# A change to a kernel

A Trainium2 kernel in raw Bass for eight cores. Each change is traced through the code before it is run; then its result is given, and at the end why.

## The inputs

From the reference program:

~~~python
kernel_name = 'mk_vit_tower_cls_d2_tok_img512_r4_559c61'
~~~

The reference program's inputs, by name, type and shape, before any split over the cores:

~~~text
x: float32 [8, 32, 32, 29]
cls_tok: float32 [1, 1, 128]
L0_tok_W: float32 [29, 128]
L0_attn_Wq: float32 [128, 512]
L0_attn_Wk: float32 [128, 512]
L0_attn_Wv: float32 [128, 1024]
L0_attn_Wo: float32 [1024, 128]
L0_attn_bo: float32 [128]
L0_attn_gamma: float32 [128]
L0_attn_beta: float32 [128]
L0_ffn_W_q: float32 [128, 1024]
L0_ffn_keys: float32 [8, 64, 2, 64]
L0_ffn_down_embed: float32 [16384, 128]
L0_ffn_up_embed: float32 [16384, 128]
L1_attn_kernel: float32 [3, 128, 128]
L1_ffn_r_w1: float32 [128, 32]
L1_ffn_r_b1: float32 [32]
L1_ffn_r_w2: float32 [32, 3]
L1_ffn_r_b2: float32 [3]
L1_ffn_wq0: float32 [128, 128]
L1_ffn_wk0: float32 [128, 128]
L1_ffn_wv0: float32 [128, 128]
L1_ffn_wo0: float32 [128, 128]
L1_ffn_wq1: float32 [128, 128]
L1_ffn_wk1: float32 [128, 64]
L1_ffn_wv1: float32 [128, 64]
L1_ffn_wo1: float32 [128, 128]
L1_ffn_wq2: float32 [128, 128]
L1_ffn_wk2: float32 [128, 16]
L1_ffn_wv2: float32 [128, 16]
L1_ffn_wo2: float32 [128, 128]
~~~

## The kernel

This version passes the check below. Parts that the changes do not touch are left out, as marked.

~~~python
import math
from contextlib import ExitStack
import numpy as np
import concourse.bass as bass
from concourse import mybir
FP32 = mybir.dt.float32
I32 = mybir.dt.int32
FR = mybir.dt.float32r
ALU = mybir.AluOpType
ACT = mybir.ActivationFunctionType
AX = mybir.AxisListType.X
CORES = 8
IMAGES = 2
SEQ = 1025
F = 29
D = 128
# ... lines 17 to 21 left out
T = 114
NT = 9
SP = T * NT
CH = 342
NC = SP // CH
LAST = SEQ - (NT - 1) * T
BANK = 512
RUN = [TOPK // (i + 1) for i in range(TOPK)]
START = [sum(RUN[:i]) for i in range(TOPK)]
NCAND = sum(RUN)
SINGLES = next(i for i in range(TOPK) if RUN[i] == 1)
REMOVED = -3.0e38
UNITS = H0 * NT
# ... lines 35 to 53 left out
def look_steps(slot):
    found = []
    for t in range(NT):
        a, b = sim_slot(2 * t), sim_slot(2 * t + 1)
        after = sim_slot(2 * t + 3) + 4 if t + 1 < NT else b + 9
        at = [a + 1, a + 1, a + 2, b + 1, b + 1, b + 2, b + 3, b + 3, b + 4, b + 4, b + 6, after]
        found += [(t, step) for step, where in enumerate(at) if where == slot]
# ... lines 61 to 96 left out
        after = maxima(stage + 1) if stage + 1 < STAGES2 else []
# ... lines 98 to 133 left out
def vit_kernel(nc, x, cls_tok, W, Wq, Wk, Wv, Wo, bo, gamma, beta, W_q, keys, down, up, qkv,
               r_w1, r_b1, r_w2, r_b2, wq, wk, wv, wo, pe, out):
    ctx = ExitStack()
    with ctx:
# ... lines 138 to 141 left out
        ps = ctx.enter_context(nc.psum_tensor("ps", [128, 8 * BANK], FP32))
# ... lines 143 to 150 left out
        ones1 = sb("ones1", [1, 128])
# ... lines 152 to 176 left out
        chosen = sb("chosen", [128, 3 * D + 2 * H1 * 4 * K1])
        w_sel = chosen[:, 0:3 * D]
        w_thrice = chosen[:, 3 * D:].rearrange("p (n h r c) -> p n h r c", n=2, h=H1, r=4)
        xnT_look = chosen[:, 0:SP]
        look_qT = chosen[:, 0:NE_HEADS * 2 * DKEY]
# ... lines 182 to 185 left out
        xn = sb("xn", [T, NT, D])
        xnT = sb("xnT", [D, SP])
        y = sb("y", [T, NT, D])
        stats = sb("stats", [T, NT, 6])
        mv = sb("mv", [T, NT, 2])
        rst = sb("rst", [T, 4, NT])
        mv_h = sb("mv_h", [T, NT, 2])
        rst_h = sb("rst_h", [T, 1, NT])
        mv_y = sb("mv_y", [T, NT, 2])
        rst_y = sb("rst_y", [T, 1, NT])
        rings = sb("rings", [T, 6, SP])
        ring = rings[:, 0:3, :]
        mring = rings[:, 3:6, :]
        xinT = ring[0:F, 0, :]
        small = sb("small", [128, 64])
        token_sums = sb("token_sums", [128, 2, 3])
        rowmax = sb("rowmax", [T, UNITS])
        rowsum = sb("rowsum", [T, UNITS])
        rrec = sb("rrec", [T, UNITS])
        stage = sb("stage", [128, 2048])
        oT = sb("oT", [D, 2, CH])
        WIDE = 17424
        arena_words = WIDE + 2 * NT * CH + 4 + 560
        arena = nc.lookup_mloc(sb("arena", [128, arena_words])).addr
        def place(name, word, shape, dt=FP32):
            word = (word + 7) // 8 * 8
            words = (math.prod(shape[1:]) + 7) // 8 * 8
            assert word + words <= arena_words
            return nc.alloc_sbuf_tensor_at(name, shape, dt, offset=arena + 4 * word), word + words
        big, o = place("big", 0, [128, WIDE])
        q_high, o = place("q_high", 0, [128, 2, SP], FR)
        q_rest, o = place("q_rest", o, [128, 2, SP], FR)
        k_both, o = place("k_both", o, [128, 2, SP], FR)
        kq_rest, o = place("kq_rest", o, [128, SP], FR)
        kq_high = nc.alloc_sbuf_tensor_at("kq_high", [128, SP], FR, offset=nc.lookup_mloc(base_).addr)
        w_vT = chosen[:, 0:H0 * D].rearrange("p (h n) -> p h n", h=H0)
        at_v = o
        v_high, o = place("v_high", o, [T, 2, NT, D], FR)
        v_whole, _ = place("v_whole", at_v, [T, 2, NT, D])
        v_rest, o = place("v_rest", o, [T, 2, NT, D], FR)
        at_pt = o
        pt_high, o = place("pt_high", o, [T, 2, NT * CH], FR)
        pt_whole, _ = place("pt_whole", at_pt, [T, 2, NT * CH])
# ... lines 229 to 235 stand in the diff
        o = 0
        v2 = big[0:T, o:o + NT * 256].rearrange("p (t h c) -> p t h c", t=NT, h=H1)
        o += NT * 256
# ... lines 239 to 245 stand in the diff
        head_rows = (slice(0, 64), slice(64, T))
        k4, o = place("k4", o, [128, 4, SP], FR)
        free_later = o
        qk_high, o = place("qk_high", o, [128, 2, SP], FR)
        mpad, o = place("mpad", o, [T, 4, NT, 128])
        prob_second, o = place("prob_second", free_later, [T, 4, NE_HEADS, NCAND])
        top = sb("top", [T, 2, 2, NE_HEADS, TOPK])
        sims = sb("sims", [T, 2, NE_HEADS * NKEYS])
        cand = stage[0:T, 0:2 * NE_HEADS * NCAND].rearrange("p (r h c) -> p r h c", r=2, h=NE_HEADS)
        left = stage[0:T, 2 * NE_HEADS * NCAND:4 * NE_HEADS * NCAND].rearrange("p (r h c) -> p r h c", r=2, h=NE_HEADS)
        best = sb("best", [T, 2, NE_HEADS, TOPK])
        look_sum = sb("look_sum", [T, 2, NE_HEADS])
        look_over = sb("look_over", [T, 2, NE_HEADS])
        wexp = sb("wexp", [T, NT, NCAND])
        hexp = sb("hexp", [T, NT, NCAND])
        wexpT = stage[0:NCAND, 0:SP]
        def prob_of(n):
            return (prob_first if n < NT else prob_second)[:, n % 4, :, :]
        max_high = sb("max_high", [T, UNITS], FR)
        loaded = signal("loaded")
        cls_loaded = signal("cls_loaded")
        xin_zero = signal("xin_zero")
        pool_setup = signal("pool_setup")
        dve_setup = signal("dve_setup")
        setup_ps = signal("setup_ps")
        setup_sb = signal("setup_sb")
        tok_w_loaded = signal("tok_w_loaded")
        late_loaded = signal("late_loaded")
        x_loaded = signal("x_loaded")
        stored = signal("stored")
        xT_ps = signal("xT_ps")
        xT_ready = signal("xT_ready")
        tok_ready = signal("tok_ready")
        tok_read = signal("tok_read")
        STAGES = ("first", "lookup", "second", "argmin", "last")
        xn_ready = [signal(f"xn_ready_{stage_}") for stage_ in STAGES]
        xnT_ps = [signal(f"xnT_ps_{stage_}") for stage_ in STAGES]
        xnT_ready = [signal(f"xnT_ready_{stage_}") for stage_ in STAGES]
        job_ps = signal("job_ps")
        high_done = signal("high_done")
        rest_done = signal("rest_done")
        moved = signal("moved")
# ... lines 288 to 306 left out
        wsum_ready = signal("wsum_ready")
        wnorm_ready = signal("wnorm_ready")
# ... lines 309 to 330 left out
        o1_ps = signal("o1_ps")
# ... lines 332 to 358 left out
        pads_zero = signal("pads_zero")
# ... lines 360 to 371 left out
        def _(sp):
# ... lines 373 to 375 left out
            def load_image(b):
# ... lines 377 to 380 left out
                sp.dma_start(xin[0:LAST, NT - 1, :], xb[T * (NT - 1) - 1:SEQ - 1, :]).then_inc(x_loaded, 16)
# ... lines 382 to 435 left out
            def finish():
# ... lines 437 to 441 left out
                sp.dma_start(out[T * (NT - 1):SEQ, :], y[0:LAST, NT - 1, :]).then_inc(stored, 16)
# ... lines 443 to 447 left out
        def _(pool):
# ... lines 449 to 452 left out
            nc.gpsimd.memset(ones1[:], 1.0)
            nc.gpsimd.memset(mring[:, :, SEQ:SP], 0.0).then_inc(pool_setup, 1)
# ... lines 455 to 468 left out
            def link(ins):
                done[0] += 1
                ins.then_inc(pool_seq, 1)
                pool.wait_ge(pool_seq, done[0])
            def candidates(n):
                pool.wait_ge(top_ready, 2 * n + 2)
                sums, logits = cand[:, n % 2, :, :], prob_of(n)
                sx, sy = top[:, n % 2, 0, :, :], top[:, n % 2, 1, :, :]
                for i in range(SINGLES):
                    w = RUN[i]
                    nc.gpsimd.tensor_tensor(sums[:, :, START[i]:START[i] + w],
                                            sx[:, :, i:i + 1].broadcast_to([T, NE_HEADS, w]),
                                            sy[:, :, 0:w], ALU.add)
                w = TOPK - SINGLES
                nc.gpsimd.tensor_tensor(sums[:, :, START[SINGLES]:NCAND], sx[:, :, SINGLES:TOPK],
                                        sy[:, :, 0:1].broadcast_to([T, NE_HEADS, w]),
                                        ALU.add).then_inc(cand_ready, 1)
                pool.wait_ge(cand_ready, n + 1)
                nc.gpsimd.tensor_tensor(logits, sums, sums[:, :, 0:1].broadcast_to([T, NE_HEADS, NCAND]),
                                        ALU.subtract).then_inc(logit_ready, 1)
            def weigh(n):
                pool.wait_ge(marked, n + 1)
                pool.wait_ge(cexp_done, n + 1)
                marks_, w = left[:, n % 2, :, :], prob_of(n)
                link(nc.gpsimd.tensor_scalar(marks_, marks_, REMOVED, None, ALU.is_equal))
                nc.gpsimd.tensor_tensor(w, w, marks_, ALU.mult).then_inc(weighed, 1)
            def normalise_weights(n):
                pool.wait_ge(wsum_ready, n + 1)
                w = prob_of(n)
                over = look_over[:, n % 2, :].rearrange("p (g a) -> p g a", a=1)
                nc.gpsimd.tensor_tensor(w, w, over.broadcast_to([T, NE_HEADS, NCAND]),
                                        ALU.mult).then_inc(wnorm_ready, 1)
            def first_lookup():
                for t in range(NT + 1):
                    if t < NT:
                        candidates(t)
                    if t >= 1:
                        normalise_weights(t - 1)
                    if t < NT:
                        weigh(t)
            def second_lookup():
                for t in range(NT, 2 * NT + 2):
                    if t < 2 * NT:
                        candidates(t)
                    if NT <= t - 1 < 2 * NT:
# ... lines 514 to 535 stand in the diff
            def copy(dst, src):
                return nc.scalar.activation(dst, src, ACT.Copy)
            def normed_T(k, dst, first):
                act.wait_ge(xnT_ps[k], 1)
                copy(dst[:].rearrange("p (c w) -> p c w", c=NC), banks(first, 3, D, CH)).then_inc(xnT_ready[k], 1)
            def summed_T(k, n):
                act.wait_ge(xnT_ps[k], 1)
                last_ = CH * (NC - 1)
                nc.scalar.activation(xnT[:, 0:last_].rearrange("p (c w) -> p c w", c=NC - 1), banks(0, NC - 1, D, CH),
                                     ACT.Copy, accum_out=token_sums[:, n, 0:1]).then_inc(xnT_ready[k], 1)
                nc.scalar.activation(xnT[:, last_:SEQ], ps[:, (NC - 1) * BANK:(NC - 1) * BANK + SEQ - last_],
                                     ACT.Copy, accum_out=token_sums[:, n, 1:2])
                copy(xnT[:, SEQ:SP], ps[:, (NC - 1) * BANK + SEQ - last_:(NC - 1) * BANK + CH]).then_inc(xnT_ready[k], 1)
            def patches(n):
                act.wait_ge(xT_ps, n)
                copy(xinT.rearrange("p (c w) -> p c w", c=NC), banks(0, 3, F, CH)).then_inc(xT_ready, 1)
            def sims_out(n):
                act.wait_ge(sim_ps, n + 1)
                if n >= 2:
                    act.wait_ge(top_ready, n - 1)
                copy(sims[:, n % 2, :], ps[0:T, 7 * BANK:8 * BANK]).then_inc(sim_sb, 1)
            def look_exp(n):
                act.wait_ge(logit_ready, n + 1)
                nc.scalar.activation(prob_of(n), prob_of(n), ACT.Exp).then_inc(cexp_done, 1)
            def look_hidden(n):
                act.wait_ge(hexp_ps, n)
                copy(hexp[:], ps[0:T, 7 * BANK:7 * BANK + NT * NCAND].rearrange(
                    "p (t c) -> p t c", t=NT)).then_inc(hidden_sb, 1)
            def weights_T(n):
                act.wait_ge(wexpT_ps, n)
                copy(wexpT.rearrange("p (c w) -> p c w", c=NC), banks(3, 3, NCAND, CH)).then_inc(wexpT_sb, 1)
            def stream():
                def high_part(i):
                    _, _, kind, head, c = JOBS[i]
                    if kind == "o":
                        return
                    if kind == "m":
                        act.wait_ge(fuse_ps, c + 1)
                        dst = (w_vT[:], w_vo[:])[c // 2][:, 4 * (c % 2):4 * (c % 2) + 4, :]
                        bank = ps[:, job_bank(i) * BANK:(job_bank(i) + 1) * BANK]
                        copy(dst.rearrange("p h n -> p (h n)"), bank).then_inc(fuse_sb, 1)
                        return
                    if kind == "s":
# ... lines 579 to 604 left out
                for s in range(STREAM + 10):
# ... lines 606 to 614 left out
                    if 0 <= u < STREAM:
                        act.wait_ge(masked, u + 1)
                        nc.scalar.activation(mring[:, u % 3, 0:SEQ], mring[:, u % 3, 0:SEQ], ACT.Exp,
                                             bias=rowmax[:, u % UNITS:u % UNITS + 1], scale=-1.0,
                                             accum_out=rowsum[:, u % UNITS:u % UNITS + 1]).then_inc(prob_ready, 1)
                    c = (s - 8) // 3
                    if (s - 8) % 3 == 0 and 0 <= c < ALL_CHUNKS:
                        act.wait_ge(pv_done, c + 1)
                        if c >= 2:
                            act.wait_ge(oproj_done, c - 1)
                        copy(oT[:, c % 2, :], ps[:, 6 * BANK:6 * BANK + CH]).then_inc(oT_ready, 1)
                    for i in jobs_at(s, 1):
                        high_part(i)
                    u = s - 2
                    if 0 <= u < STREAM:
                        c, j = u // 3, u % 3
                        act.wait_ge(probT_ps, u + 1)
                        if j == 0 and c >= 2:
                            act.wait_ge(pv_done, c - 1)
                        dst = pt_whole if u // NT in WHOLE_HEADS else pt_high
                        dst = dst[:, c % 2, :].rearrange("p (i k q) -> p i k q", i=NC, k=3)
                        copy(dst[:, :, :, T * j:T * (j + 1)],
                             banks(3, 3, T, CH).rearrange("p i (k q) -> p i k q", k=3)).then_inc(probT_high, 1)
                    for i in jobs_at(s, 2):
                        high_part(i)
                    for t in look_exps(s):
                        look_exp(t)
            def second_projections():
                normed_T(2, xnT, 0)
                act.wait_ge(q1_ps, 1)
                nc.scalar.activation(q1T.rearrange("p (c w) -> p c w", c=NC), banks(0, 3, D, CH),
                                     ACT.Copy, scale=0.125).then_inc(q1_act, 1)
                act.wait_ge(q1_ps, 2)
                copy(k1T.rearrange("p (c w) -> p c w", c=NC), banks(3, 3, D, CH)).then_inc(k1_ready, 1)
                act.wait_ge(q1_ps, 3)
                copy(v1.rearrange("p (c j) d -> p c (j d)", c=NC), banks(0, 3, T, 3 * D)).then_inc(q1_act, 1)
            def look_and_attend():
                sims_out(LOOKS)
                sims_out(LOOKS + 1)
                for s in range(NT + 1):
                    u = s - 1
                    if 0 <= u:
                        act.wait_ge(p1T_ps, u + 1)
                        if u >= 2:
                            act.wait_ge(o1_ps, u - 1)
                        copy(pt1[:, u % 2, :, :].rearrange("p (i k) q -> p i (k q)", i=NC),
                             banks(3, 3, T, CH)).then_inc(p1T_sb, 1)
                    if s < NT:
# ... lines 663 to 669 stand in the diff
                        sims_out(LOOKS + 2 * s + 2)
                        sims_out(LOOKS + 2 * s + 3)
                    if s == HIDDEN_STEP:
                        look_hidden(2)
                    if 0 <= u:
                        look_exp(NT + u)
            def routed_setup():
                summed_T(4, 1)
                act.wait_ge(route_in, 1)
                nc.scalar.activation(small[0:1, 16:19], small[0:1, 13:16], ACT.Exp,
                                     accum_out=small[0:1, 19:20]).then_inc(route_exp, 1)
                for i, (kind, g, c) in enumerate(BUILDS):
                    act.wait_ge(build_ps, i + 1)
                    if i >= 2 * NC:
                        act.wait_ge(build_read, i - 2 * NC + 1)
                    dst = qk_high[:, "qk".index(kind), CH * c:CH * (c + 1)]
                    src = ps[:, i % BUILD_BANKS * BANK:i % BUILD_BANKS * BANK + CH]
                    if kind == "q":
                        copy(dst, src).then_inc(build_high, 1)
                    else:
                        nc.scalar.activation(dst, src, ACT.Identity, bias=mark[:, 2:3],
                                             scale=1.0).then_inc(build_high, 1)
            def result_chunk(gc):
                g, c = gc // NC, gc % NC
                act.wait_ge(pv3_quad, (gc + 1) * NT)
                copy(o2T[:, g, CH * c:CH * (c + 1)], ps[:, 4 * BANK:4 * BANK + CH]).then_inc(o3_sb, 1)
            def routed_attention():
                for m in range(QUADS + 1):
                    if m < QUADS:
                        kk = LAST if m % NT == NT - 1 else T
                        for n in (2 * m, 2 * m + 1):
                            act.wait_ge(s3_ps, n + 1)
                            if n >= 4:
                                act.wait_ge(pv3_quad, n // 2 - 1)
                            nc.scalar.activation(p2[0:kk, n % 4, :, :], banks(2 * (n % 2), 2, kk, CH),
                                                 ACT.Exp).then_inc(p3_ready, 1)
                    if m > 0 and m % NT == 0:
                        result_chunk(m // NT - 1)
            def load(dst, src):
                NLOAD[0] += 16
                act.dma_start(dst, src).then_inc(loaded, 16)
            load(w_vo[:], Wv.rearrange("m (h d) -> m h d", h=H0))
            load(bo_t[:], bass.AP(bo.tensor, 0, [[0, T], [1, D]]))
            load(w_o0[:], Wo.rearrange("(h d) n -> d h n", h=H0))
            patches(1)
            patches(2)
            normed_T(0, xnT, 3)
            stream()
            act.wait_ge(hidden_sb, 1)
            nc.scalar.activation(hexp[:], hexp[:], ACT.Gelu).then_inc(gelu_done, 1)
            weights_T(1)
            second_projections()
            normed_T(1, xnT_look, 0)
            look_and_attend()
            act.wait_ge(hidden_sb, 2)
            nc.scalar.activation(hexp[:], hexp[:], ACT.Gelu).then_inc(gelu_done, 1)
            weights_T(2)
# ... lines 727 to 732 stand in the diff
        def _(dve):
            dve.wait_ge(pool_setup, 2)
            nc.vector.tensor_copy(rank[:], rank_i[:])
            nc.vector.reduce_max(mark[:], marks[:].rearrange("p n j c -> p n (j c)"),
                                 axis=AX).then_inc(dve_setup, 1)
            dve.wait_ge(dve_setup, 1)
            nc.vector.tensor_scalar(q_sign[:], mark[:, 0:1], -1.0, None, ALU.mult)
            nc.vector.tensor_tensor(k_sign[:], mark[:, 2:3], mark[:, 1:2], ALU.subtract).then_inc(dve_setup, 1)
            dve.wait_ge(dve_setup, 2)
            done = [0]
            def link(ins):
                done[0] += 1
                ins.then_inc(dve_seq, 1)
                dve.wait_ge(dve_seq, done[0])
            def stats_of(src):
                for t in range(NT):
                    last = nc.vector.bn_stats(stats[:, t, :], src[:, t, :])
                link(last)
            RSTD_STEPS = 12
            def rstd_step(step, eps):
                r, a, c, v = (rst[:, i, :] for i in range(4))
                if step == 0:
                    for t in range(NT):
                        last = nc.vector.bn_aggr(mv[:, t, :], stats[:, t, :])
                    link(last)
                elif step == 1:
                    link(nc.vector.tensor_scalar_add(v, mv[:, :, 1], eps))
                elif step == 2:
                    link(nc.vector.tensor_scalar(r.bitcast(I32), v.bitcast(I32), -0.5, 1597463007.0,
                                                 ALU.mult, ALU.add))
                elif step % 3 == 0:
                    link(nc.vector.tensor_tensor(a, r, r, ALU.mult))
                elif step % 3 == 1:
                    link(nc.vector.scalar_tensor_tensor(c, a, -0.5, v, ALU.mult, ALU.mult))
                else:
                    link(nc.vector.scalar_tensor_tensor(r, c, 1.5, r, ALU.add, ALU.mult))
            def rstd(eps):
                for step in range(RSTD_STEPS):
                    rstd_step(step, eps)
            def rstd_of(src, eps):
                stats_of(src)
                rstd(eps)
            def normalise(dst, src, first=0, end=NT):
# ... lines 776 to 783 left out
            def row_max(first, dst):
                return nc.vector.tensor_reduce(dst, ps[0:T, first:first + SEQ], axis=AX, op=ALU.max, negate=True)
# ... lines 786 to 821 left out
            def stream():
                dve.wait_ge(loaded, NLOAD[0])
                nc.vector.tensor_tensor(y[:], xn[:], over_tiles(bo_t), ALU.add)
                def rest(i):
# ... lines 826 to 828 left out
                    if kind == "v":
                        src = v_high[:, head % 2, 3 * c:3 * c + 3, :].rearrange("p t d -> p (t d)")
                        dst = v_rest[:, head % 2, 3 * c:3 * c + 3, :].rearrange("p t d -> p (t d)")
                        whole = bank[0:T, 0:3 * D]
                    else:
                        part = slice(CH * c, CH * (c + 1))
                        src, dst, whole = kq_high[:, part], kq_rest[:, part], bank[:, 0:CH]
                    nc.vector.tensor_tensor(dst, whole, src.bitcast(FP32), ALU.subtract).then_inc(rest_done, 1)
# ... lines 837 to 839 left out
                for s in range(STREAM + 10):
# ... lines 841 to 844 left out
                    if (s - 9) % 3 == 0 and 0 <= c < ALL_CHUNKS:
                        at = 3 * c % UNITS
                        link(nc.vector.reciprocal(rrec[:, at:at + 3], rowsum[:, at:at + 3]))
                        dve.wait_ge(oproj_done, c + 1)
                        sum_ = y if c < CHUNKS else xn
                        for j in range(3):
                            t = (3 * c + j) % NT
                            last = nc.vector.scalar_tensor_tensor(
                                sum_[:, t, :], ps[0:T, 7 * BANK + j * D:7 * BANK + (j + 1) * D],
                                rrec[:, at + j:at + j + 1], sum_[:, t, :], ALU.mult, ALU.add)
                        last.then_inc(y_added, 1)
                    if s < STREAM:
# ... lines 857 to 859 left out
                        link(nc.vector.tensor_scalar(mring[:, s % 3, 0:SEQ], ring[:, s % 3, 0:SEQ], 0.0,
                                                     MASKED * math.sqrt(K0), ALU.is_equal, ALU.mult))
                        nc.vector.tensor_tensor_reduce(
                            out=mring[:, s % 3, 0:SEQ], in0=ring[:, s % 3, 0:SEQ], in1=mring[:, s % 3, 0:SEQ],
# ... lines 864 to 884 left out
            def attended():
# ... lines 886 to 889 left out
                normalise(xn, h_new).then_inc(xn_ready[1], 1)
# ... lines 891 to 941 left out
                if step == 3:
                    last.then_inc(marked, 1)
                else:
                    link(last)
            def weight_sums(n):
                dve.wait_ge(weighed, n + 1)
                link(nc.vector.reduce_sum(look_sum[:, n % 2, :], prob_of(n), axis=AX))
                nc.vector.reciprocal(look_over[:, n % 2, :], look_sum[:, n % 2, :]).then_inc(wsum_ready, 1)
            def over_heads(n):
                dve.wait_ge(wnorm_ready, n + 1)
                nc.vector.reduce_sum(wexp[:, n % NT, :], prob_of(n).rearrange("p h c -> p c h"),
                                     axis=AX).then_inc(heads_added, 1)
            def look_step(n, step):
                if step < 6:
                    best_of_side(2 * n + step // 3, step % 3)
                elif step < 10:
                    mark_best(n, step - 6)
                elif step == 10:
                    weight_sums(n)
                else:
                    over_heads(n)
            def expert_weights(n):
                dve.wait_ge(gelu_done, n)
                dve.wait_ge(heads_added, n * NT)
                nc.vector.tensor_tensor(wexp[:], wexp[:], hexp[:], ALU.mult).then_inc(wexp_ready, 1)
            def look_and_attend():
                for s in range(NT + 4):
                    if s < NT:
                        best_of_tile(NT + s)
                        dve.wait_ge(s1_ps, s + 1)
                        row_max(0, rowmax[:, s:s + 1]).then_inc(s1_max, 1)
                    u = s - 2
                    if 0 <= u < NT:
                        link(nc.vector.reciprocal(rrec[:, u:u + 1], rowsum[:, u:u + 1]))
                        dve.wait_ge(o1_ps, u + 1)
                        nc.vector.tensor_scalar(y[:, u, :], ps[0:T, 6 * BANK:6 * BANK + D], rrec[:, u:u + 1], None,
                                                ALU.mult).then_inc(o1_read, 1)
                    if 0 <= s - 1 < NT:
                        for step in range(4):
                            mark_best(NT + s - 1, step)
                    if 0 <= u < NT:
                        weight_sums(NT + u)
                    if 0 <= s - 3 < NT:
# ... lines 985 to 991 stand in the diff
                link(nc.vector.tensor_copy(rst_y[:], rst[:, 0:1, :]))
            def select_case(keep):
                mean, rs = mv[:, :, 0], rst[:, 0, :]
                drop = small[0:T, 30:30 + NT]
                link(nc.vector.tensor_scalar(drop, keep, -1.0, 1.0, ALU.mult, ALU.add))
                nc.vector.tensor_tensor(mv_h[:, :, 0], mv_h[:, :, 0], drop, ALU.mult)
                nc.vector.tensor_tensor(rst_h[:, 0, :], rst_h[:, 0, :], drop, ALU.mult)
                nc.vector.tensor_tensor(mean, mv_y[:, :, 0], keep, ALU.mult)
                link(nc.vector.tensor_tensor(rs, rst_y[:, 0, :], keep, ALU.mult))
                nc.vector.tensor_tensor(mean, mean, mv_h[:, :, 0], ALU.add)
                link(nc.vector.tensor_tensor(rs, rs, rst_h[:, 0, :], ALU.add))
            def add_attended():
                dve.wait_ge(xnT_ready[3], 2)
                nc.vector.tensor_tensor(small[:, 8:9], token_sums[:, 0, 0:1], token_sums[:, 0, 1:2],
                                        ALU.add).then_inc(xsum_ready, 1)
                for n in range(2):
                    dve.wait_ge(ksum_ps, n + 1)
                    nc.vector.tensor_copy(small[:, 6 + n:7 + n], ps[:, 6 * BANK:6 * BANK + 1]).then_inc(ksum_ready, 1)
                keep = small[0:T, 40:40 + NT]
                dve.wait_ge(rs_ps, 1)
                rs, eq = small[0:T, 20:20 + NT], small[0:T, 30:30 + NT]
                link(nc.vector.memset(rs, -3.0e38))
                nc.vector.tensor_scalar(rs[:, 0:NT - 1], ps[0:T, 7 * BANK:7 * BANK + NT - 1], -1.0, None, ALU.mult)
                link(nc.vector.tensor_scalar(rs[0:LAST, NT - 1:NT], ps[0:LAST, 7 * BANK + NT - 1:7 * BANK + NT],
                                             -1.0, None, ALU.mult))
                nc.vector.reduce_max(small[0:T, 2:3], rs, axis=AX).then_inc(rs_part, 1)
                dve.wait_ge(rs_all, 1)
                link(nc.vector.scalar_tensor_tensor(eq, rs, small[0:T, 4:5], rank[:], ALU.is_equal, ALU.mult))
                nc.vector.reduce_max(small[0:T, 3:4], eq, axis=AX).then_inc(rs_part, 1)
                dve.wait_ge(rs_all, 2)
                link(nc.vector.tensor_scalar(keep, rank[:], small[0:T, 5:6], None, ALU.not_equal))
                select_case(keep)
                for t in range(NT):
                    last = nc.vector.scalar_tensor_tensor(h[:, t, :], y[:, t, :], keep[:, t:t + 1], h[:, t, :],
                                                          ALU.mult, ALU.add)
                link(last)
            def routed_setup():
                dve.wait_ge(xnT_ready[4], 2)
                nc.vector.tensor_scalar(small[:, 9:10], token_sums[:, 1, 0:1], token_sums[:, 1, 1:2], 1.0 / SEQ,
                                        ALU.add, ALU.mult).then_inc(mean_ready, 1)
                dve.wait_ge(r1_ps, 1)
                nc.vector.tensor_scalar(small[0:RH, 10:11], ps[0:RH, 6 * BANK:6 * BANK + 1], rb1[:], 0.0,
                                        ALU.add, ALU.max).then_inc(r1_ready, 1)
                dve.wait_ge(r2_ps, 1)
                lg, ex, oh = small[0:1, 13:16], small[0:1, 16:19], small[0:1, 50:53]
                link(nc.vector.tensor_tensor(lg, ps[0:1, 7 * BANK:7 * BANK + 3], rb2[:], ALU.add))
                link(nc.vector.reduce_max(small[0:1, 12:13], lg, axis=AX))
                nc.vector.tensor_scalar(lg, lg, small[0:1, 12:13], None, ALU.subtract).then_inc(route_in, 1)
                dve.wait_ge(route_exp, 1)
                link(nc.vector.reciprocal(small[0:1, 11:12], small[0:1, 19:20]))
                link(nc.vector.tensor_scalar(lg, ex, small[0:1, 11:12], None, ALU.mult))
                link(nc.vector.reduce_max(small[0:1, 12:13], lg, axis=AX))
                link(nc.vector.tensor_scalar(oh, lg, small[0:1, 12:13], None, ALU.is_equal))
                link(nc.vector.tensor_tensor(small[0:1, 54:55], oh[:, 0:1], oh[:, 1:2], ALU.mult))
                link(nc.vector.tensor_tensor(oh[:, 1:2], oh[:, 1:2], small[0:1, 54:55], ALU.subtract))
                link(nc.vector.tensor_tensor(small[0:1, 55:56], oh[:, 0:1], oh[:, 1:2], ALU.add))
                nc.vector.tensor_scalar(oh[:, 2:3], small[0:1, 55:56], -1.0, 1.0, ALU.mult,
                                        ALU.add).then_inc(onehot, 1)
                dve.wait_ge(onehot_ps, 1)
                link(nc.vector.tensor_copy(small[:, 57:60], ps[:, 6 * BANK:6 * BANK + 3]))
                def choose(dst, parts):
                    link(nc.vector.tensor_scalar(dst, parts[0], small[:, 57:58], None, ALU.mult))
                    for i in (1, 2):
                        link(nc.vector.scalar_tensor_tensor(dst, parts[i], small[:, 57 + i:58 + i], dst,
# ... lines 1056 to 1064 left out
                for i, (kind, g, c) in enumerate(BUILDS):
# ... lines 1066 to 1068 left out
                    for dst, rows in zip(q_head, head_rows) if kind == "q" else [(k4, slice(0, T))]:
# ... lines 1070 to 1079 left out
            def routed_values():
                dve.wait_ge(pads_zero, 2)
                dve.wait_ge(v2_ps, NC)
                for c in range(NC):
                    last = nc.vector.tensor_copy(
                        v2[:, 3 * c:3 * c + 3, :, 0:K1],
# ... lines 1086 to 1088 left out
            third_max = stage[0:T, SP + CH:SP + CH + NC * PASS1].rearrange("p (n c) -> p n c", c=NC)
            def stage_max(stage):
# ... lines 1091 to 1097 left out
                heads = mpad[:, 2 * p:2 * p + 2, 3 * c:3 * c + 3, :].rearrange("p g t (j m) -> p g (t j) m", j=2)
# ... lines 1099 to 1101 left out
            def ring_step(r, kind, n, c):
                dve.wait_ge(ring_ps, r + 1)
                bank = ps[:, (5 + r % 3) * BANK:(6 + r % 3) * BANK]
                if kind == "max":
                    width = min(CH, SEQ - CH * c)
# ... lines 1107 to 1113 left out
                elif kind == "shift":
                    part = slice(CH * c, CH * (c + 1))
                    for q, rows in zip(q_head, head_rows):
# ... lines 1117 to 1119 left out
                elif kind == "sum":
                    over = small[0:T, 20:20 + 3 * 4]
# ... lines 1122 to 1140 left out
            normalise(xn, h).then_inc(xn_ready[0], 1)
            first_tokens(h_new, 2)
            dve.wait_ge(xn_ready[0], 1)
# ... lines 1144 to 1152 left out
            normalise(y, h).then_inc(xn_ready[2], 1)
# ... lines 1154 to 1163 left out
            normalise(xn, h_new).then_inc(xn_ready[3], 1)
            add_attended()
            dve.wait_ge(xnT_ps[3], 1)
            normalise(xn, h).then_inc(xn_ready[4], 1)
            routed_setup()
        @block.tensor
        def _(pe_):
            def mm(out_, lhsT, rhs, start=True, stop=True):
                return nc.tensor.matmul(out_, lhsT, rhs, start=start, stop=stop)
            def look_weights(c):
# ... lines 1174 to 1178 left out
                if c < 2:
                    for n in range(4):
                        at = (4 * c + n) * 128
                        last = nc.tensor.transpose(ps[:, first + n * 128:first + (n + 1) * 128],
                                                   look_q[:, at:at + 128], ident[:])
# ... lines 1184 to 1201 left out
            def tokens_T(src, width, first=0):
                for t in range(NT):
                    at = (first + t // 3) * BANK + (t % 3) * T
                    last = nc.tensor.transpose(ps[0:width, at:at + T], src[:, t, :], ident[0:T, 0:T])
                return last
            def by_token(first, xT_, rhs):
                for t in range(NT):
                    at = (first + t // 3) * BANK + (t % 3) * D
                    last = mm(ps[0:T, at:at + D], xT_[:, T * t:T * (t + 1)], rhs)
                return last
            def normed_T(k, first):
                pe_.wait_ge(xn_ready[k], 1)
# ... lines 1214 to 1244 left out
            def stream():
# ... lines 1246 to 1301 left out
                for s in range(STREAM + 10):
# ... lines 1303 to 1316 left out
                    if 0 <= c < ALL_CHUNKS:
# ... lines 1318 to 1327 left out
                        for kt in range(3 * j, 3 * j + 3):
                            if c // NC in WHOLE_HEADS:
                                last = mm(ps[:, 6 * BANK:6 * BANK + CH], v_whole[:, par, kt, :],
                                          pt_whole[:, c % 2, CH * kt:CH * (kt + 1)],
                                          start=(kt == 0), stop=(kt == NT - 1))
                                continue
                            for n, (vp, pp) in enumerate(((v_high, pt_high), (v_high, pt_rest), (v_rest, pt_high))):
                                last = mm(ps[:, 6 * BANK:6 * BANK + CH], vp[:, par, kt, :],
                                          pp[:, c % 2, CH * kt:CH * (kt + 1)], start=(kt == 0 and n == 0),
                                          stop=(kt == NT - 1 and n == 2))
# ... lines 1338 to 1342 left out
                    if 0 <= u < STREAM:
# ... lines 1344 to 1346 left out
                        for kt in range(NT):
                            at = (3 + kt // 3) * BANK + (kt % 3) * T
                            last = nc.tensor.transpose(ps[0:T, at:at + T], mring[:, u % 3, T * kt:T * (kt + 1)],
# ... lines 1350 to 1352 left out
                        job(i)
            def values(m):
                gc, kt = m // NT, m % NT
                kk = LAST if kt == NT - 1 else T
                pe_.wait_ge(p3_ready, 2 * m + 2)
                if m == 0:
                    pe_.wait_ge(v2_ready, 1)
                if kt == 0 and gc >= 1:
                    pe_.wait_ge(o3_sb, gc)
                for j in range(4):
                    last = mm(ps[32 * j:32 * j + 32, 4 * BANK:4 * BANK + CH],
                              v2[0:kk, kt, 4 * (gc // NC) + j, :], p2[0:kk, 2 * (m % 2) + j // 2, j % 2, :],
                              start=(kt == 0), stop=(kt == NT - 1))
                last.then_inc(pv3_quad, 1)
            def look_hidden():
                for t in range(NT):
                    at = 7 * BANK + t * NCAND
                    last = mm(ps[0:T, at:at + NCAND], xnT_look[:, T * t:T * (t + 1)], w_down[:])
                last.then_inc(hexp_ps, 1)
            def more_similarities(n):
                pe_.wait_ge(sim_sb, n)
                similarities(n)
            def second_projections():
                three_chunks(0, w_a1[:, 0, :], xnT).then_inc(q1_ps, 1)
                three_chunks(3, w_a1[:, 1, :], xnT).then_inc(q1_ps, 1)
                pe_.wait_ge(q1_act, 1)
                by_token(0, xnT, w_a1[:, 2, :]).then_inc(q1_ps, 1)
                pe_.wait_ge(q1_act, 2)
            def look_and_attend():
                similarities(LOOKS)
                more_similarities(LOOKS + 1)
                pe_.wait_ge(k1_ready, 1)
                for s in range(NT + 2):
                    if s < NT:
                        if s >= 1:
                            pe_.wait_ge(p1_ready, s)
                        for c0, c1 in ((0, 512), (512, 1024), (1024, SEQ)):
                            last = mm(ps[0:T, c0:c1], q1T[:, T * s:T * (s + 1)], k1T[:, c0:c1])
                        last.then_inc(s1_ps, 1)
                    u = s - 1
                    if 0 <= u < NT:
                        pe_.wait_ge(p1_ready, u + 1)
                        if u >= 1:
# ... lines 1396 to 1402 stand in the diff
                    if 0 <= u < NT:
                        pe_.wait_ge(p1T_sb, u + 1)
                        if u >= 1:
                            pe_.wait_ge(o1_read, u)
                        for kt in range(NT):
                            last = mm(ps[0:T, 6 * BANK:6 * BANK + D], pt1[:, u % 2, kt, :], v1[:, kt, :],
                                      start=(kt == 0), stop=(kt == NT - 1))
                        last.then_inc(o1_ps, 1)
                    if s + 1 < NT:
                        if s == HIDDEN_STEP + 1:
                            pe_.wait_ge(hidden_sb, 2)
                        more_similarities(LOOKS + 2 * s + 2)
                        more_similarities(LOOKS + 2 * s + 3)
                    if s == HIDDEN_STEP:
                        pe_.wait_ge(sim_sb, LOOKS + 2 * s + 4)
                        look_hidden()
            def row_sums():
                pe_.wait_ge(sim_sb, 2 * LOOKS)
                nc.tensor.transpose(ps[:, 7 * BANK:7 * BANK + D], w_a1[:, 0, :], ident[:]).then_inc(q1_ps, 1)
                normed_T(3, 0)
                pe_.wait_ge(xsum_ready, 1)
                mm(ps[:, 6 * BANK:6 * BANK + 1], w_a1[:, 1, :], small[:, 8:9]).then_inc(ksum_ps, 1)
                pe_.wait_ge(ksum_ready, 1)
                pe_.wait_ge(q1_act, 3)
                mm(ps[:, 6 * BANK:6 * BANK + 1], w_qT, small[:, 6:7]).then_inc(ksum_ps, 1)
                pe_.wait_ge(ksum_ready, 2)
                for t in range(NT):
                    last = mm(ps[0:T, 7 * BANK + t:7 * BANK + t + 1], xnT[:, T * t:T * (t + 1)], small[:, 7:8])
                last.then_inc(rs_ps, 1)
            def routed_setup():
                normed_T(4, 0)
                pe_.wait_ge(mean_ready, 1)
                mm(ps[0:RH, 6 * BANK:6 * BANK + 1], rw1[:], small[:, 9:10]).then_inc(r1_ps, 1)
                pe_.wait_ge(r1_ready, 1)
                mm(ps[0:1, 7 * BANK:7 * BANK + 3], small[0:RH, 10:11], rw2[:]).then_inc(r2_ps, 1)
                pe_.wait_ge(onehot, 1)
                mm(ps[:, 6 * BANK:6 * BANK + 3], ones1[:], small[0:1, 50:53]).then_inc(onehot_ps, 1)
                pe_.wait_ge(wsel_ready, 1)
                for i, (kind, g, c) in enumerate(BUILDS):
                    if i >= BUILD_BANKS:
                        pe_.wait_ge(build_read, i - BUILD_BANKS + 1)
                    w = w_thrice[:, "qk".index(kind), 2 * g:2 * g + 2, :, :].rearrange("p h r c -> p (h r c)")
                    mm(ps[:, i % BUILD_BANKS * BANK:i % BUILD_BANKS * BANK + CH], w,
                       xnT[:, CH * c:CH * (c + 1)]).then_inc(build_ps, 1)
                pe_.wait_ge(build_read, len(BUILDS))
                pe_.wait_ge(pads_zero, 1)
                for r in items_at(-1):
                    ring_item(r)
                    if r % 6 == 5 and r // 6 < NC:
                        for t in range(r // 6 * 3, r // 6 * 3 + 3):
                            at = t // 3 * BANK + t % 3 * D
                            last = mm(ps[0:T, at:at + D], xnT[:, T * t:T * (t + 1)], w_sel[:, 2 * D:3 * D])
# ... lines 1455 to 1458 left out
            def ring_item(r):
# ... lines 1460 to 1466 left out
                elif kind == "shift":
                    pe_.wait_ge(m_ready, n // 2 * NC + c + 1)
                    for i in range(3):
                        last = nc.tensor.transpose(bank[:, T * i:T * (i + 1)], mpad[:, n, 3 * c + i, :], ident[0:T, 0:T])
# ... lines 1471 to 1489 left out
            def routed_attention():
                for m in range(QUADS + 2):
                    thirds = in_thirds(items_at(m), m < QUADS)
                    if m < QUADS:
                        gc, kt = m // NT, m % NT
                        c = gc % NC
                        pe_.wait_ge(ring_read, through_ring("shift", 2 * (gc // NC) + 1, c))
                        kk = LAST if kt == NT - 1 else T
                        for n in (2 * m, 2 * m + 1):
                            if n >= 2:
                                pe_.wait_ge(p3_ready, n - 1)
                            for j in range(2):
                                g = 2 * (gc // NC) + n % 2
                                at = (2 * (n % 2) + j) * BANK
                                last = mm(ps[0:kk, at:at + CH], k4[0:T, g, T * kt:T * kt + kk],
# ... lines 1505 to 1534 left out
def position_table():
    position = np.arange(2 * (SEQ - 1), dtype=np.float32)[:, None]
    div_term = np.exp(np.arange(0, D, 2, dtype=np.float32) * (-math.log(10000.0) / D))
    pe = np.zeros((2 * (SEQ - 1), D), dtype=np.float32)
    pe[:, 0::2] = np.sin(position * div_term)
    pe[:, 1::2] = np.cos(position * div_term)
    table = np.zeros((SP, D), np.float32)
    table[1:SEQ] = pe[:SEQ - 1]
    return table
def kernel(**inputs):
# ... lines 1545 to 1553 left out
    out = nc.dram_tensor("out", (SEQ, D), FP32, kind="ExternalOutput").ap()
    a = [aps[n] for n in _INS]
    last = a[19:]
# ... lines 1557 to 1559 left out
    cores = [{**arrays, "in_x": np.ascontiguousarray(x[[c, 0]])} for c in range(CORES)]
    r = run_bass_kernel_spmd(nc, cores, core_ids=list(range(CORES)))
    return np.stack([r.results[c]["out"] for c in range(CORES)])
~~~

## The check

Each version is built for the chip and then run in the instruction-level simulator with its race detector on. The run must end, and the outputs must be finite and agree with the reference within bounds. A version can fail by a data race, a semaphore race, a deadlock, NaN or inf, wrong values, a read of memory that it has not written, or a refusal by the build. The simulator fills memory that was never written with NaN and refuses most reads of bytes that still belong to an earlier tile.

## Change 1, to the kernel above

~~~diff
--- before.py
+++ after.py
@@ -229,7 +229,7 @@
         pt_rest, o = place("pt_rest", o, [T, 2, NT * CH], FR)
         q1T = big[:, 0:SP]
         k1T = big[:, SP:2 * SP]
-        w_qT = big[:, 0:D]
+        w_qT = chosen[:, 0:D]
         v1 = big[0:T, 2 * SP:2 * SP + NT * D].rearrange("p (t n) -> p t n", t=NT)
         o = 2 * SP + NT * D
         pt1 = big[0:T, o:o + 2 * SP].rearrange("p (r k q) -> p r k q", r=2, k=NT)
@@ -239,7 +239,7 @@
         o2T = big[:, o:o + 2 * SP].rearrange("p (g s) -> p g s", g=2)
         o += 2 * SP
         p2 = big[0:T, o:o + 8 * CH].rearrange("p (r j q) -> p r j q", r=4, j=2)
-        o += 8 * CH
+        o = max(o + 8 * CH, 2 * SP + NT * D + 4 * SP)
         q_even, o = place("q_even", o, [T, 4, SP], FR)
         q_odd = nc.alloc_sbuf_tensor_at("q_odd", [T, 4, SP], FR, offset=nc.lookup_mloc(rings).addr)
         q_head = (q_even, q_odd)
@@ -514,22 +514,25 @@
                         weigh(t - 1)
                     if NT <= t - 2:
                         normalise_weights(t - 2)
+                    if t == NT + 3:
+                        nc.gpsimd.memset(mpad[:], 0.0)
+                    if t == NT + 4:
+                        pool.wait_ge(wnorm_ready, t - 1)
+                        link(nc.gpsimd.memset(q_even[head_rows[1], :, :].bitcast(FP32), 0.0))
+                    if t == NT + 5:
+                        nc.gpsimd.memset(q_odd[head_rows[0], :, :].bitcast(FP32), 0.0).then_inc(pads_zero, 1)
             first_lookup()
             pool.wait_ge(wexp_ready, 1)
             nc.gpsimd.memset(wo_all, 0.0).then_inc(routes_free, 1)
             second_lookup()
             pool.wait_ge(top_ready, 2 * LOOKS)
             nc.gpsimd.memset(w_thrice[:, :, :, 3, :], 0.0).then_inc(thrice_zero, 1)
+            pool.wait_ge(o1_ps, NT)
+            link(nc.gpsimd.memset(v2, 0.0))
             for k in range(2):
                 pool.wait_ge(rs_part, k + 1)
                 nc.gpsimd.partition_all_reduce(small[0:T, 4 + k:5 + k], small[0:T, 2 + k:3 + k], T,
                                                bass.bass_isa.ReduceOp.max).then_inc(rs_all, 1)
-            pool.wait_ge(xn_ready[4], 1)
-            nc.gpsimd.memset(v2, 0.0)
-            link(nc.gpsimd.memset(mpad[:], 0.0))
-            link(nc.gpsimd.memset(q_even[head_rows[1], :, :].bitcast(FP32), 0.0))
-            nc.gpsimd.memset(q_odd[head_rows[0], :, :].bitcast(FP32), 0.0).then_inc(pads_zero, 1)
-            pool.wait_ge(pads_zero, 1)
             nc.gpsimd.memset(v2[:, :, :, K1:K1 + 1], 1.0).then_inc(pads_zero, 1)
         @block.scalar
         def _(act):
@@ -663,7 +666,7 @@
                         act.wait_ge(s1_max, s + 1)
                         if s >= 2:
                             act.wait_ge(p1T_ps, s - 1)
-                        nc.scalar.activation(mring[:, s % 2, 0:SEQ], ps[0:T, 0:SEQ], ACT.Exp,
+                        nc.scalar.activation(rings[:, 4 + s % 2, 0:SEQ], ps[0:T, 0:SEQ], ACT.Exp,
                                              bias=rowmax[:, s:s + 1], scale=1.0,
                                              accum_out=rowsum[:, s:s + 1]).then_inc(p1_ready, 1)
                     if s + 1 < NT:
@@ -727,6 +730,7 @@
             act.wait_ge(q1_ps, 4)
             copy(w_qT, ps[:, 7 * BANK:7 * BANK + D]).then_inc(q1_act, 1)
             summed_T(3, 0)
+            nc.scalar.activation(small[0:1, 62:63], ones1[:, 0:1], ACT.Exp)
             routed_setup()
             routed_attention()
         @block.vector
@@ -985,7 +989,7 @@
                         over_heads(NT + s - 3)
             def both_cases():
                 dve.wait_ge(p1T_ps, NT)
-                whole = rings[:].rearrange("p r s -> p (r s)")[:, 0:NT * D].rearrange("p (t d) -> p t d", t=NT)
+                whole = rings[:].rearrange("p r s -> p (r s)")[:, 4 * SP:4 * SP + NT * D].rearrange("p (t d) -> p t d", t=NT)
                 link(nc.vector.tensor_tensor(whole, h[:], y[:], ALU.add))
                 rstd_of(whole, LN_EPS)
                 nc.vector.tensor_copy(mv_y[:], mv[:])
@@ -1396,7 +1400,7 @@
                             pe_.wait_ge(p1T_sb, u)
                         for kt in range(NT):
                             at = (3 + kt // 3) * BANK + (kt % 3) * T
-                            last = nc.tensor.transpose(ps[0:T, at:at + T], mring[:, u % 2, T * kt:T * (kt + 1)],
+                            last = nc.tensor.transpose(ps[0:T, at:at + T], rings[:, 4 + u % 2, T * kt:T * (kt + 1)],
                                                        ident[0:T, 0:T])
                         last.then_inc(p1T_ps, 1)
                     u = s - 2
~~~

### Trace

1. The diff in order.
   - `w_qT` moves from `big[:, 0:D]` to `chosen[:, 0:D]`.
   - The offset before `q_even` becomes `max(o + 8 * CH, 2 * SP + NT * D + 4 * SP)`.
   - Pool clears `mpad`, `q_even` rows 64:114 and `q_odd` rows 0:64 inside `second_lookup`, at t = 12, 13 and 14. `q_odd` gives the first `pads_zero`.
   - Pool clears `v2` after `o1_ps` 9. The waits on `xn_ready[4]` and on `pads_zero` 1 go.
   - The second attention's exp output and PE's transposes move from `mring[:, s % 2]` to `rings[:, 4 + s % 2]`.
   - ACT gains an `Exp` into `small[0:1, 62:63]`.
   - `whole` moves to word 4*SP of `rings`.

2. Layout, with SP = 1026, CH = 342, NT = 9, NC = 3, D = 128. In `big`: `q1T` 0..1026, `k1T` 1026..2052, `v1` 2052..3204, `pt1` 3204..5256. For the routed stage: `v2` 0..2304, `o2T` 2304..4356, `p2` 4356..7092. The new maximum is max(7092, 2052+1152+4104 = 7308) = 7308, rounded to 7312. Then `q_even` is 7312..11416, `k4` 11416..15520, `qk_high` 15520..17576 (2052 padded to 2056), `mpad` 17576..22184. `arena_words` = 17424+6156+4+560 = 24144, so the assert in `place` holds with 1960 words spare. Total SBUF is unchanged.

3. Does the early `mpad` memset at t = 12 hit live data? `prob_second` starts at `free_later` = 15520 and is still used by lookups 9 to 17. Its size is 4*NE_HEADS*NCAND words. `left` is `stage[0:T, 2 * NE_HEADS * NCAND:4 * NE_HEADS * NCAND]` inside a 2048-word tensor and must rearrange fully, so the size is at most 2048. It ends by 17568, below 17576. The other former tenants are `pt_high` and `pt_whole` (both 11808..17968) and `pt_rest` (17968..24128), read by PE in `stream`. `candidates(12)` waits `top_ready` 26, which rests on similarities that PE issues after its stream. Matmuls complete in program order, so those reads are over.

4. The `q_even` memset at t = 13 covers 7312..11416. During the second attention the arena holds `q1T`, `k1T`, `v1`, `pt1` up to 5256, and `prob_second` from 15520. Neither touches it. The wait is `wnorm_ready` t-1 = 12. At t = 13 Pool has just issued `normalise_weights(11)`, whose increment makes 12. The wait can therefore be met and forms no cycle.

5. The `q_odd` memset at t = 14 covers `rings` words 0..4104, that is rows 0 to 3. The old attention used `mring` 0 and 1, rows 3 and 4, so row 3 would have collided. The new code uses rows 4 and 5, from word 4104. `whole` is 4104..5256, also clear. Stream readers of rows 0..3 finished before the second lookup by the chain in step 3. DVE's own stream work precedes its `top_ready` increments.

6. Are rows 4 and 5 ready for the attention? At s = 0 row 4 is written, at s = 1 row 5, at s = 2 row 4 after `p1T_ps` 1, at s = 8 row 4 after `p1T_ps` 7. PE reads `rings[:, 4 + u % 2, ...]` up to column 1026, while exp writes only 0:1025. Column 1025 belongs to `mring[:, :, SEQ:SP]`, cleared for all three rows (3, 4, 5), and the printed stream writes stop at SEQ. No NaN enters there. ACT waited for every `probT_ps` in its stream, so the former transposes of these rows are done.

7. `whole` overlaps rows 4 and 5. `dve.wait_ge(p1T_ps, NT)` puts it after the ninth transpose group, so after every exp. Its words up to 1152 past row 4's start stay within the 6156 words.

8. `v2` is cleared after `o1_ps` 9. It overlays `q1T`, `k1T` and the first 252 words of `v1`. PE's loop runs s to 10, giving u = 0..8 and nine increments. The last o1 matmul comes after all score matmuls, and the Trainium skill's "TensorE: Matmul & The Clock Gate" says matmuls start and end in program order. Those reads are closed. The remaining reader of words 0..128 in the old layout was `w_qT`, read for `ksum_ps` 2 after this point. That is the reason for its move.

9. Is `chosen[:, 0:128]` free for `w_qT`? Its last contents are `xnT_look`, read by similarities and `look_hidden`. PE issues the transpose with `q1_ps` 4 after `sim_sb` 2*LOOKS, behind those reads, and ACT copies only after `q1_ps` 4. PE reads `w_qT` after `q1_act` 3. Pool's early `w_thrice` clear starts at word 384, outside it. DVE reuses the place as `w_sel` after `onehot_ps`, and it has waited `ksum_ps` 2 first. The order holds on both sides.

10. Counts of `pads_zero`: `q_odd` gives 1, the ones memset gives 2. PE waits 1 before ring items that use `mpad` and the q buffers, and DVE waits 2 before `v2`. Does 1 cover `mpad`, which has no increment of its own? "GPSIMD Engine Reference" has each core work through instructions in turn, and an increment needs all eight cores, so a later full completion covers it. The `q_even` memset is also linked. The ones memset follows `link(memset(v2, 0.0))`, so zeros cannot land over ones. That link also follows the first increment on the queue, so dropping the wait on `pads_zero` 1 leaves the increments ordered.

11. DVE writes `q_even` rows 0:64 and `q_odd` rows 64:114 from `head_rows`, while Pool clears the complementary rows. `mpad` writes are in left-out lines 1091 to 1101. The printed ring steps wait `ring_ps`, behind PE's `pads_zero` 1.

12. Deadlock: Pool's new `o1_ps` wait precedes `rs_all`. The o1 products need ACT copies, `o1_read`, and similarities needing `top_ready`. None waits on `rs_all`, `pads_zero` or `xn_ready[4]`.

13. The new ACT `Exp` reads `ones1[:, 0:1]`, shape [1, 1], written by Pool before `pool_setup`. ACT is behind that through DVE's setup and many handshakes. Its destination `small` column 62 meets none of the printed columns (up to 60), and nothing printed reads it. The operands are legal SBUF ones.

14. Forecast: no fault is found. The riskiest access is the Pool clear of `q_odd` during the second attention, closed by the move to `rings[:, 4 + s % 2, ...]` and by `whole` at 4*SP. The `v2` clear is next, closed by `pool.wait_ge(o1_ps, NT)` and the new home of `w_qT`. Hidden direct uses of these buffers remain the uncertainty.

Verdict before the run: it passes the check (chance of passing: 86 in 100).

### Result

The version passed the check. It also gave the right result on a Trainium2 chip.

## Why change 1 passed

A near version failed with a data race:

~~~text
RaceCondition: Serialization hazard (Pool instruction with Q7 core 4 writing SBUF partitions 64-79 then Pool instruction with Q7 core 0 writing SBUF partitions 64-79): the earlier instruction is Pool instruction #197 and engine Pool is only synchronized with Pool instructions through #195 when the current instruction issues; two Q7 cores both reading, or both writing, the same 16 SBUF partitions at the same time can corrupt data and hang the Pool engine (seen on trn2 hardware). Make the Pool engine wait for the earlier instruction's completion before it issues the current one.
Earlier instruction:
[cut]
~~~

From that version to this one:

~~~diff
--- before.py
+++ after.py
@@ -518,5 +518,6 @@
                         nc.gpsimd.memset(mpad[:], 0.0)
                     if t == NT + 4:
-                        nc.gpsimd.memset(q_even[head_rows[1], :, :].bitcast(FP32), 0.0)
+                        pool.wait_ge(wnorm_ready, t - 1)
+                        link(nc.gpsimd.memset(q_even[head_rows[1], :, :].bitcast(FP32), 0.0))
                     if t == NT + 5:
                         nc.gpsimd.memset(q_odd[head_rows[0], :, :].bitcast(FP32), 0.0).then_inc(pads_zero, 1)
~~~

The tightest place is the `q_even` clear at t = 13 on Pool. `head_rows[1]` is rows 64:114. The message's rule is that two Q7 cores writing the same 16 partitions at once can corrupt data. Cores count from the operand's start partition, so core 0 serves 64-79 in this memset but core 4 serves them in any Pool instruction on rows 0:114. "GPSIMD Engine Reference" adds that consecutive Pool instructions are no barrier between cores.

Just before it, `weigh(12)` issues a linked compare and an unwaited multiply. `normalise_weights(11)` then waits `wsum_ready` 12 and issues an unwaited multiply that increments `wnorm_ready` to 12. The message's synchronisation through #195, with #197 earlier, fits compare, multiply, multiply. The clear is the only printed Pool instruction that starts at partition 64, so it is the one in which core 0 writes partitions 64-79. The operands are cut from the message, but by that count the earlier instruction is the multiply of `normalise_weights(11)`, on core 4.

`pool.wait_ge(wnorm_ready, t - 1)` waits for 12, that multiply's completion. `link(...)` guards the other side, before `candidates(14)` on rows 0:114; dropping the link alone was not run. The `q_odd` clear starts at partition 0, so its cores match its neighbours' and it needs neither line. Space and the `rings`, `v2` and `w_qT` lifetimes also hold in the printed lines.

The trace in hindsight. Step 9 is loose in one number: `w_thrice` starts at word 384, but the cleared slice `w_thrice[:, :, :, 3, :]` starts 3 * K1 words later, still outside `w_qT`. The steps on buffer lifetimes (3 to 9) carried the forecast. Step 4 reached the deciding lines and counted `wnorm_ready` 12 correctly, but asked only whether the wait "forms no cycle"; it never asked what the wait protects. Step 10 noted the link without the shift of cores at start partition 64, and step 14 ranked the `q_odd` clear riskiest, so the real hazard was left unnamed. Steps 9, 11 and 12 lean partly on left-out lines (`w_sel` writes, `mpad` writes, DVE steps). The pass settles those doubts for the simulator, and the separate chip run gave the right result.

To carry over. When a Pool instruction whose operand starts at a nonzero partition is moved among Pool instructions starting at 0, map each Q7 core from each operand's start and check for a completion wait before and after it wherever different cores meet on the same 16 partitions.
